# A change to a kernel

A Trainium2 kernel in raw Bass. Each change is traced through the code before it is run; then its result is given, and at the end why.

## The inputs

From the reference program:

~~~python
kernel_name = 'mk_perceiver_d1_seqx_r8_0be8db'
~~~

The reference program's inputs, by name, type and shape:

~~~text
x: float32 [1, 64, 512]
ctx_4096: float32 [1, 6272, 512]
L0_xattn_Wq: float32 [512, 4096]
L0_xattn_bq: float32 [4096]
L0_xattn_Wkv: float32 [512, 2048]
L0_xattn_bkv: float32 [2048]
L0_xattn_Wo: float32 [4096, 512]
L0_xattn_bo: float32 [512]
L0_attn_codes_attn: int32 [4, 512, 512]
L0_attn_scales_attn: float32 [4, 512, 8]
L0_attn_codes_gu: int32 [2, 1792, 512]
L0_attn_scales_gu: float32 [2, 1792, 8]
L0_attn_codes_down: int32 [512, 1792]
L0_attn_scales_down: float32 [512, 28]
L0_attn_lora_A_h: float32 [6, 16, 512]
L0_attn_lora_A_down: float32 [16, 1792]
L0_attn_lora_B_attn: float32 [4, 512, 16]
L0_attn_lora_B_gu: float32 [2, 1792, 16]
L0_attn_lora_B_down: float32 [512, 16]
L0_ffn_W_base: float32 [512, 512]
L0_ffn_b_base: float32 [512]
L0_ffn_enc0: float32 [32, 512]
L0_ffn_enc1: float32 [8, 512]
L0_ffn_coefs0: float32 [3, 512, 32]
L0_ffn_coefs1: float32 [3, 512, 8]
L0_ffn_mask0: bool [3, 512, 32]
L0_ffn_mask1: bool [3, 512, 8]
~~~

## The kernel

This version passes the check below. Parts that the changes do not touch are left out, as marked.

~~~python
from contextlib import ExitStack
import numpy as np
import concourse.bass as bass
from concourse import mybir
ALU = mybir.AluOpType
ACT = mybir.ActivationFunctionType
AX_X = mybir.AxisListType.X
F32 = mybir.dt.float32
F32R = mybir.dt.float32r
I32 = mybir.dt.int32
U16 = mybir.dt.uint16
U8 = mybir.dt.uint8
BF16 = mybir.dt.bfloat16
P = 128
HID = 512
KT = HID // P
TOK = 64
KEYS = 6272
D = 128
NKV = 8
G = 4
NH = NKV * G
ROWS = G * TOK
RT = ROWS // P
CT = 7
CHUNK = CT * P
NCH = KEYS // CHUNK
HALF = CHUNK // 2
SCALE = float(1.0 / np.sqrt(D))
FFN = 1792
FT = FFN // P
RANK = 16
R0, R1, NEXP = 32, 8, 3
RR = R0 + R1
QBLK = 64
NF4 = [-1.0, -0.6961928009986877, -0.5250730514526367, -0.39491748809814453, -0.28444138169288635,
       -0.18477343022823334, -0.09105003625154495, 0.0, 0.07958029955625534, 0.16093020141124725,
       0.24611230194568634, 0.33791524171829224, 0.44070982933044434, 0.5626170039176941,
       0.7229568362236023, 1.0]
TW = 512
def lines_above():
    return [(NF4[p + 1] - NF4[p], NF4[p] - (NF4[p + 1] - NF4[p]) * p) for p in (8, 10, 12, 14)]
def lines_below():
    slopes = [NF4[p] - NF4[p + 1] for p in (0, 2, 4)] + [(NF4[5] - NF4[7]) / 2.0]
    return [(a, -NF4[p] - a * p) for a, p in zip(slopes, (0, 2, 4, 6))]
LINES = lines_above() + lines_below()
ATT_TILES = 4 * KT
GU_COLS = 2 * FFN // TW
GU_TILES = KT * GU_COLS
NT = ATT_TILES + GU_TILES + FT
EXTRA = NT - NCH * NKV
PIECE = CHUNK // 4
PIECES = KT * (CHUNK // PIECE)
PT_TILES = 4
PLACES = 5
FIRST_WQ_PIECE = 5
def ctx_piece(s, pair, place):
    if s > 0:
        piece = PLACES * pair + place
    elif pair == 0:
        piece = (0, 1, PIECES, 2, 3)[place]
    else:
        piece = PLACES * pair + place - 1
    return piece if piece < PIECES and s < NCH - 1 else None
EPS = 1e-5
HIGHEST = 3.0e38
def split_matmuls(nc, out, hi, lo, rhi, rlo, start=True, stop=True):
    nc.tensor.matmul(out, hi, rhi, start=start, stop=False)
    nc.tensor.matmul(out, hi, rlo, start=False, stop=False)
    return nc.tensor.matmul(out, lo, rhi, start=False, stop=stop)
def wait_apart(eng, sem, value, passed):
    eng.wait_ge(sem, value)
    eng.sem_inc(passed, 1)
def perceiver_block(nc, x, ctx_t, wq, bq, wkv, bk, bv, wo, bo, codes, scales, lora_a, lora_a_down, lora_b,
                    lora_b_down, w_base, b_base, enc, coefs, mask, fourier, ident_in, out):
    with ExitStack() as top:
        def sem(name):
            return top.enter_context(nc.semaphore(name))
        where = {}
        def sb(stack, name, shape, dt):
            handle = stack.enter_context(nc.sbuf_tensor(name, shape, dt))
            where[name] = nc.sbuf_base - 4 * int(np.prod(shape[1:]))
            return handle
        def psum(stack, name, shape):
            return stack.enter_context(nc.psum_tensor(name, shape, F32))
        weights = nc.dram_tensor("expanded_weights", [NT - EXTRA, P, TW], F32).ap()
        ident = sb(top, "ident", [P, P], F32)
        acc = sb(top, "acc", [P, NKV, RT, D], F32)
        denom = sb(top, "denom", [P, NKV, RT], F32)
        mins = sb(top, "mins", [P, NKV, RT, 4], F32)
        bv_sb = sb(top, "bv_sb", [P, NKV], F32)
        phase1 = ExitStack()
        wkv_hi = sb(phase1, "wkv_hi", [P, KT, 2 * NKV * D], F32R)
        wkv_lo = sb(phase1, "wkv_lo", [P, KT, 2 * NKV * D], F32R)
        q_hi = sb(phase1, "q_hi", [P, NKV, ROWS], F32R)
        q_lo = sb(phase1, "q_lo", [P, NKV, ROWS], F32R)
        bk_sb = sb(phase1, "bk_sb", [P, NKV], F32)
        even_hi = sb(phase1, "ctx_even_hi", [P, KT, CHUNK], F32R)
        even_lo = sb(phase1, "ctx_even_lo", [P, KT, CHUNK], F32R)
        whole(nc, ctx_t, x, wq, bq, wkv, bk, bv, codes, scales, weights, wo, bo, lora_a, lora_a_down, lora_b, lora_b_down,
              w_base, b_base, enc, coefs, mask, fourier, ident_in, out, ident, acc, denom, mins, bk_sb, bv_sb, wkv_hi,
              wkv_lo, q_hi, q_lo, even_hi, even_lo, where, sem, sb, psum)
        phase1.close()
def whole(nc, ctx_t, x, wq, bq, wkv, bk, bv, codes, scales, weights, wo, bo, lora_a, lora_a_down, lora_b, lora_b_down,
          w_base, b_base, enc, coefs, mask, fourier, ident_in, out, ident, acc, denom, mins, bk_sb, bv_sb, wkv_hi,
          wkv_lo, q_hi, q_lo, even_hi, even_lo, where, sem, sb, psum):
    with ExitStack() as st:
        ctx_st = sb(st, "ctx_st", [P, PIECE], F32)
        ctx_hi = [even_hi, sb(st, "ctx_odd_hi", [P, KT, CHUNK], F32R)]
        ctx_lo = [even_lo, sb(st, "ctx_odd_lo", [P, KT, CHUNK], F32R)]
        v_hi = sb(st, "v_hi", [P, CT, 2 * D], F32R)
# ... lines 112 to 119 left out
        o_t = sb(st, "o_t", [P, ROWS], F32)
# ... lines 121 to 138 left out
        pt_psum, pt_rounded, pt_split = sem("pt_psum"), sem("pt_rounded"), sem("pt_split")
        o_psum, o_out, ot_psum, ot_added = sem("o_psum"), sem("o_out"), sem("ot_psum"), sem("ot_added")
        code_in, scale_in = sem("code_in"), sem("scale_in")
        code_narrow, offsets_ready = sem("code_narrow"), sem("offsets_ready")
# ... lines 143 to 146 left out
        NB = NCH * NKV
        ACT_LINES = ((2, 2), (5, 5), (1, 1), (4, 4))
        SPLIT_TILE = 4
        def value_tiles(i):
            if i in (0, NB - 2):
                return range(CT)
            if i in (1, NB - 1):
                return range(0)
            return range(SPLIT_TILE) if i % 2 == 0 else range(SPLIT_TILE, CT)
# ... lines 156 to 166 left out
        def v_use(s, h, t):
            return kv_number["v", (NKV * s + h) // 2, t]
        def k_use(s, h, c):
            return kv_number["k", NKV * s + h, c]
        LAST_KV = v_use(NCH - 1, NKV - 2, CT - 1)
        def v_bank(i, t):
            if i == NB - 2 and t >= SPLIT_TILE:
                return 1 - t % 2
            return t % 2
        LATE_QUERY = 6
        def query_place(h):
            return p_o[:, 0:TW // 2] if h < LATE_QUERY else p_ot[:, 0:TW // 2]
        def k_place(h, c):
            return p_s[:, 0, 0:HALF] if c == 0 else p_kv[:, h % 2, 0:HALF]
        def s_place(h, c, r):
            return p_s[:, r, 0:HALF] if c == 0 else p_kv[:, r if h % 2 == 0 else 1 - r, 0:HALF]
        RING_ODD = 6
        WB = RING_ODD + 4 * (NKV // 2)
        WO_SLOTS = NH // 2
        SLOTS = (NH + NT - EXTRA) // 2 + KT // 2
        ITEMS = SLOTS + KT // 2
        GU_FIRST = ATT_TILES
        GU_PAIRS = GU_COLS // 2
        GU_STEPS = GU_PAIRS + 1
        LAST = GU_COLS - 1
        UPPER = slice(TOK, 2 * TOK)
        LOWER = slice(0, TOK)
        FOUR = range(WO_SLOTS + 3 * KT // 2, WO_SLOTS + 3 * KT // 2 + KT // 2)
        AHEAD = ((0, 3), (3, 6), (6, 9), (9, 12), (12, 14), (14, 16), (16, 18), (18, 22))
        SUMMED = range(WO_SLOTS, WO_SLOTS + 3 * KT // 2)
        LAST_I = NB - 1
        def over(name, shape, place, skip=0):
            return nc.alloc_sbuf_tensor_at(name, shape, F32, offset=where[place] + skip)
        wkv_raw = over("wkv_raw", [P, KT, 2 * NKV * D], "wkv_lo")
        ctx_raw = over("ctx_raw", [P, KT, CHUNK], "ctx_even_lo")
# ... lines 202 to 217 left out
        ring_lo = over("ring_lo", [P, KT, 2 * NKV * D], "wkv_lo")
        def place_in_turn(place, tensors):
            got, skip = [], 0
            for name, shape in tensors:
                got.append(over(name, shape, place, skip))
                skip += -(-4 * int(np.prod(shape[1:])) // 32) * 32
            return got
# ... lines 225 to 245 left out
        WO_BANK, TURN_BANK, RANK_BANK, QKV_BANK, DOWN_BANK = 2, 3, 4, 5, 7
        GU_BANKS = (5, 6, 2)
# ... lines 248 to 254 left out
        q_psum, q_out, q_turned, q_biased = sem("q_psum"), sem("q_out"), sem("q_turned"), sem("q_biased")
# ... lines 256 to 263 left out
        HALF_COLS = [slice(i * TW // 2, (i + 1) * TW // 2) for i in range(2)]
        HALVES = (LOWER, UPPER)
# ... lines 266 to 275 left out
        def tile_quarters(n):
            m = n % WB
            if m < RING_ODD:
                return ring_odd[:, m].rearrange("p t (b c) -> p (t b) c", b=2)
            pair, which = divmod(m - RING_ODD, 4)
            slab = ring_hi if which % 2 == 0 else ring_lo
            first = (which // 2 * NKV + 2 * pair) * D
            return slab[:, :, first:first + 2 * D]
        def last_use(m):
            if m < RING_ODD:
                return v_use(NCH - 2, NKV - 2, CT - 1)
            pair, which = divmod(m - RING_ODD, 4)
            if which < 2:
                return k_use(NCH - 1, 2 * pair, 1)
            return v_use(NCH - 1, 2 * pair, CT - 1)
        def tile_of(n, j):
            return tile_quarters(n)[:, 2 * j:2 * j + 2]
        def as_quarters(bank):
            return bank.rearrange("p (b c) -> p b c", b=2)
        def tile_number(n, j):
            tile = 2 * n - NH - (KT if n > FOUR[-1] else 0)
            pair, k = divmod((tile - GU_FIRST) // 2, KT)
            if tile >= GU_FIRST and pair < GU_PAIRS:
                return GU_FIRST + 2 * KT * pair + KT * j + k
            return tile + j
        def tile_source(n, j):
# ... lines 302 to 308 left out
        SECOND_KEY = NKV
        def wkv_piece(slab, w):
            if w == 0 or w == SECOND_KEY:
                return slab[:, :, (w // NKV) * D:(w // NKV + 1) * D]
            first = (w % 2 * NKV + w // 2 * 2) * D
            return slab[:, :, first:first + 2 * D]
        def wkv_turn(w):
            return 2 if w == SECOND_KEY else w if w < 2 else w + 1
        FIRST_PARTS = ((0, 0, 1), (0, 1, 1), (1, 0, 2), (2, 0, 1), (2, 1, 1), (3, 0, 1), (3, 1, 1))
        FIRST_DONE = ((1, 2), (3, 3), (4, 5), (6, 7))
        def place_of(k):
            return 2 * (k % 2) + k // 2
        TURNS = ("z", "a", "y", "z2")
        def step(name):
            if name not in names:
                names[name] = sem(name)
            return names[name]
        block = st.enter_context(nc.Block())
        @block.sync
        def _(sp):
            def load_ctx(s, piece, first=False):
                if not first:
                    sp.wait_ge(ctx_split, PIECES * (s - 1) + piece)
                k, q = piece // 4, piece % 4
                sp.dma_start(ctx_st[:], ctx_t[s, k, :, q * PIECE:(q + 1) * PIECE]).then_inc(ctx_in, 16)
            def codes_of(n, first=False):
                if not first:
                    sp.wait_ge(code_narrow, n)
                sp.dma_start(code[:], codes[n]).then_inc(code_in, 16)
            def scales_of(n, first=False):
                if not first:
                    sp.wait_ge(scaled, n)
                for b in range(2):
                    sp.dma_start(scale[b * QBLK:(b + 1) * QBLK, :],
                                 scales[n, b].partition_broadcast(QBLK)).then_inc(scale_in, 16)
# ... lines 344 to 354 left out
            def tile_out(n):
                sp.wait_ge(scaled, n + 1)
                sp.dma_start(weights[n], slots[:, 3, :]).then_inc(weight_out, 16)
            def move_probs(i):
                if i > 0:
                    sp.wait_ge(pt_psum, 4 * i)
                for r in range(RT):
                    sp.wait_ge(exp_ready, 2 * i + 1 + r)
                    sp.dma_start(probs_r[:, r].bitcast(F32), probs[:, r]).then_inc(probs_moved, 16)
            def ring_slots(h):
                first, end = AHEAD[h]
                sp.wait_ge(kv_psum, max(last_use(m) for m in range(first, end)) + 1)
                for n in range(first, end):
                    load_slot(n)
            def load_wq(h):
                if h >= 2:
                    sp.wait_ge(q_psum, h - 1)
                sp.dma_start(wq_sb[h % 2][:], wq[:, :, h * TW:(h + 1) * TW]).then_inc(wq_in[h % 2], 16)
            def load_wkv(w):
                sp.dma_start(wkv_piece(wkv_raw, w), wkv_piece(wkv, w)).then_inc(wkv_in[w], 16)
# ... lines 375 to 387 left out
            def chunk(s, last):
                for pair in range(NKV // 2):
                    n = NKV * s + 2 * pair
                    start = n == 0
                    def load(place):
                        piece = ctx_piece(s, pair, place)
                        if piece is not None:
                            load_ctx(s + 1, piece, start and piece == 0)
                    end = last and pair == NKV // 2 - 1
                    if start:
                        load_wq(3)
# ... lines 399 to 427 left out
                    if last:
                        ring_slots(2 * pair)
                    if last and pair == 0:
                        for dst, src in ((co, coefs), (mk, mask)):
                            sp.dma_start(dst[:], src).then_inc(coef_in, 16)
# ... lines 433 to 436 left out
                    if end:
                        ring_slots(2 * pair + 1)
                        for dst, src in rows:
                            sp.dma_start(dst, src).then_inc(rows_in, 16)
# ... lines 441 to 451 left out
                    if last and not end:
                        ring_slots(2 * pair + 1)
            chunk(0, False)
            for s in range(1, NCH - 1):
# ... lines 456 to 469 left out
        def _(pool):
            def split_ctx(s, piece, half):
                n, k = PIECES * (s - 1) + piece, piece // 4
                keys = slice(piece % 4 * PIECE, (piece % 4 + 1) * PIECE)
                wait_apart(pool, ctx_rounded, n + 1, pool_passed)
                nc.gpsimd.tensor_tensor(ctx_lo[half][:, k, keys], ctx_st[:], ctx_hi[half][:, k, keys].bitcast(F32),
                                        ALU.subtract).then_inc(ctx_split, 1)
            def narrow(n, first=False):
                wait_apart(pool, code_in, 16 * (n + 1), pool_passed)
                if not first:
                    wait_apart(pool, act_lines, 4 * n, pool_passed)
                    wait_apart(pool, pool_lines, 4 * n, pool_passed)
                nc.gpsimd.tensor_copy(code16[:], code[:]).then_inc(code_narrow, 1)
            def line(j, slot):
                nc.gpsimd.tensor_scalar(slots[:, slot, :], code16[:], LINES[j][0], LINES[j][1], ALU.mult,
                                        ALU.add).then_inc(pool_lines, 1)
# ... lines 486 to 493 left out
            def last_lines(n):
                wait_apart(pool, merged, 6 * n + 2, pool_passed)
                line(7, 1)
                line(6, 3)
            def join(n):
# ... lines 499 to 505 left out
                if n == NB:
                    wait_apart(pool, w_used, WO_SLOTS + len(FOUR), pool_passed)
                place = slots[:, 3, :] if n < NB else extra[:, n - NB, :]
                nc.gpsimd.tensor_tensor(place, slots[:, 0, :], scale[:], ALU.mult).then_inc(scaled, 1)
            def sum_coefs():
                wait_apart(pool, coef_in, 32, pool_passed)
# ... lines 512 to 537 left out
            def chunk(s, par, last):
                for pair in range(NKV // 2):
                    n = NKV * s + 2 * pair
                    def split(place):
                        piece = ctx_piece(s, pair, place)
                        if piece is not None:
                            split_ctx(s + 1, piece, 1 - par)
                    if s == 0 and pair == 2:
                        wait_apart(pool, q_split, NKV, pool_passed)
                        nc.gpsimd.memset(acc[:, NKV // 2:NKV], 0.0).then_inc(cleared, 1)
                    if last and pair == 1:
                        sum_coefs()
                    end = last and pair == NKV // 2 - 1
                    last_lines(n)
                    narrow(n + 1)
                    split(0)
                    add_rowsum(n, 2 * pair)
                    split(1)
                    join(n)
# ... lines 557 to 560 left out
                    split(3)
                    add_rowsum(n + 1, 2 * pair + 1)
                    if end:
                        wait_apart(pool, kv_psum, LAST_KV + 1, pool_passed)
# ... lines 565 to 592 left out
        def _(pe):
            def project_keys(place, half, h, c, k):
                cols = slice(h * D, (h + 1) * D)
                keys = slice(c * HALF, (c + 1) * HALF)
                m = split_matmuls(nc, place, wkv_hi[:, k, cols], wkv_lo[:, k, cols],
                                  ctx_hi[half][:, k, keys], ctx_lo[half][:, k, keys],
                                  start=(k == 0), stop=(k == KT - 1))
                if k == KT - 1:
                    m.then_inc(kv_psum, 1)
            def turn_output(i):
                pe.wait_ge(o_out, i + 1)
                if i == 0:
                    pe.wait_ge(q_biased, NKV)
                else:
                    pe.wait_ge(ot_added, i)
                for r in range(RT):
                    m = nc.tensor.transpose(p_ot[:, r * D:(r + 1) * D], o_t[:, r * P:(r + 1) * P], ident[:])
                m.then_inc(ot_psum, 1)
            def turn_probs(i, c):
                if i < NB - 1:
                    pe.wait_ge(probs_moved, 32 * (i + 1))
                else:
                    pe.wait_ge(exp_ready, 2 * i + 2)
                if 4 * i + c >= 2:
                    pe.wait_ge(pt_split, 4 * i + c - 1)
                for t in range(2 * c, min(2 * c + 2, CT)):
                    for r in range(RT):
                        col = (t % 2) * ROWS + r * P
                        keys = slice(t * P, (t + 1) * P)
                        if i < NB - 1:
                            m = nc.tensor.transpose(p_t[:, c % 2, col:col + P].bitcast(F32R), probs_r[:, r, keys], ident_r[:])
                        else:
                            m = nc.tensor.transpose(p_t[:, c % 2, col:col + P], probs[:, r, keys], ident[:])
                m.then_inc(pt_psum, 1)
            def query_product(h):
                pe.wait_ge(wq_in[h % 2], 16 * (h // 2 + 1))
                if h >= LATE_QUERY:
                    pe.wait_ge(q_biased, h)
                elif h >= 1:
                    pe.wait_ge(q_out, h)
                for k in range(KT):
                    for i in range(2):
                        m = nc.tensor.matmul(query_place(h)[HALVES[i], :], xt[:, k], wq_sb[h % 2][:, k, HALF_COLS[i]],
                                             start=(k == 0), stop=(k == KT - 1))
                m.then_inc(q_psum, 1)
            def query_turn(h):
                pe.wait_ge(q_out, h + 1)
                if h >= 1:
                    pe.wait_ge(q_biased, h)
                for k in range(2):
                    m = nc.tensor.transpose(p_ot[:, ROWS + k * P:ROWS + (k + 1) * P], q_part[:, k * D:(k + 1) * D], ident[:])
                m.then_inc(q_turned, 1)
# ... lines 645 to 655 left out
            def value_tile(i, h, half, t):
                use = kv_number["v", i // 2, t]
                pe.wait_ge(scores_out, 4 * i + 4)
                pe.wait_ge(kv_split, use - 1)
                pair = h // 2 * 2
                cols = slice((NKV + pair) * D, (NKV + pair + 2) * D)
                for k in range(KT):
                    keys = slice(t * P, (t + 1) * P)
                    m = split_matmuls(nc, p_kv[:, v_bank(i, t), 0:2 * D], ctx_hi[half][:, k, keys],
                                      ctx_lo[half][:, k, keys], wkv_hi[:, k, cols], wkv_lo[:, k, cols],
                                      start=(k == 0), stop=(k == KT - 1))
                m.then_inc(kv_psum, 1)
            def weigh_values(i, first, last):
                if first == 0 and i > 0:
                    pe.wait_ge(o_out, i)
                pe.wait_ge(pt_split, 4 * i + (2 if last <= PT_TILES else 4))
                pe.wait_ge(kv_split, kv_number["v", i // 2, last - 1] + 1)
                d = slice((i % 2) * D, (i % 2 + 1) * D)
                for t in range(first, last):
                    m = split_matmuls(nc, p_o[:, 0:ROWS], v_hi[:, t, d], v_lo[:, t, d], pt_hi[:, t % PT_TILES],
                                      pt_lo[:, t % PT_TILES], start=(t == 0), stop=(t == CT - 1))
                if last == CT:
                    m.then_inc(o_psum, 1)
            used = [0]
            def next_slot():
                n = used[0]
                used[0] += 1
                pe.wait_ge(w_in[n % WB], 32 * (n // WB + 1))
                return n
# ... lines 685 to 691 left out
            def stream_apart(bank, lhs, first):
                n = next_slot()
                for j in range(2):
                    m = nc.tensor.matmul(as_quarters(bank[HALVES[j], :]), lhs, tile_of(n, j), start=first, stop=False)
                m.then_inc(w_used, 1)
            def turn(src, dst):
                for k in range(2):
                    m = nc.tensor.transpose(dst[:, k * P:(k + 1) * P], src[:, k * P:(k + 1) * P], ident[:])
                m.then_inc(step("turned"), 1)
            def mean_and_turn(n, src):
                pe.wait_ge(step("rows"), n + 1)
                nc.tensor.matmul(pb[RANK_BANK][:, 2 * P:2 * P + TOK], row_sums[:, n:n + 1].broadcast_to([P, P]),
                                 two_idents[:], start=True, stop=True).then_inc(step("mean_psum"), 1)
                turn(src, pb[TURN_BANK])
            def swap_moments(n):
                pe.wait_ge(step("moments"), n + 1)
                for i in range(2):
                    m = nc.tensor.matmul(pb[TURN_BANK][HALVES[i], 3 * P:3 * P + 6], ident[:, HALVES[1 - i]],
                                         stats[:, n, 0], start=True, stop=True)
                m.then_inc(step("swapped"), 1)
            def into_rank(dst, lhs, rhs, name):
                for k in range(len(lhs)):
                    m = nc.tensor.matmul(dst, lhs[k], rhs[k], start=(k == 0), stop=(k == len(lhs) - 1))
                m.then_inc(step(name), 1)
# ... lines 716 to 721 left out
                    m = nc.tensor.transpose(pb[h % 2][:, r * P:(r + 1) * P], acc[:, h, r, :], ident[:])
                m.then_inc(attn_turned, 1)
            def add_low_rank(bank, lhs, rhs):
                for i in range(2):
                    m = nc.tensor.matmul(bank[HALVES[i], 0:TW // 2], lhs, rhs[:, HALF_COLS[i]], start=False, stop=True)
                return m
            def project_out(h, half=None):
                pe.wait_ge(attn_t, h + 1)
                for g in range(0, G, 2) if half is None else (2 * half,):
                    stream(wo_psum, [ot[:, h, (g + j) * TOK:(g + j + 1) * TOK] for j in range(2)], h + g == 0,
                           h == NKV - 1 and g == G - 2)
            def next_keys(i, h, half, c):
                nh, nhalf = (h + 1, half) if h + 1 < NKV else (0, 1 - half)
                if c == 0:
                    pe.wait_ge(scores_out, 4 * i + 1)
                else:
                    pe.wait_ge(scores_out, 4 * i + 4)
                    pe.wait_ge(kv_split, kv_number["k", i, 1] - 1)
                for k in range(KT):
                    project_keys(k_place(h, c), nhalf, nh, c, k)
            def first_block(h, half):
                scores(0, h)
                query_product(1)
                pe.wait_ge(wkv_split, wkv_turn(1) + 1)
                for t in value_tiles(0):
                    if t == 0:
                        query_turn(1)
                    if t == 2:
                        query_product(2)
                    if t == 4:
                        query_turn(2)
                    if t == 5:
                        query_product(3)
                    value_tile(0, h, half, t)
                query_turn(3)
                query_product(4)
                pe.wait_ge(wkv_split, wkv_turn(SECOND_KEY) + 1)
                next_keys(0, h, half, 0)
                query_turn(4)
                query_product(5)
                next_keys(0, h, half, 1)
            def block_work(s, h, half):
                i = NKV * s + h
                scores(i, h)
                if i == 1:
                    query_turn(5)
                    pe.wait_ge(ident_r_in, 16)
                if i == 2:
                    query_product(7)
                turn_probs(i - 1, 0)
                turn_probs(i - 1, 1)
                if s == 0 and h + 1 < NKV:
                    pe.wait_ge(wkv_split, wkv_turn((h + 1) // 2 * 2) + 1)
                if h + 1 == NKV:
                    pe.wait_ge(ctx_split, PIECES * (s + 1))
                next_keys(i, h, half, 0)
                if i == 2:
                    query_turn(7)
                weigh_values(i - 1, 0, SPLIT_TILE)
                turn_probs(i - 1, 2)
                turn_probs(i - 1, 3)
                if i > 2:
                    turn_output(i - 2)
                if s == 0 and h % 2 == 0:
                    pe.wait_ge(wkv_split, wkv_turn(h + 1) + 1)
                for t in value_tiles(i)[:SPLIT_TILE]:
                    value_tile(i, h, half, t)
                if i == 2:
                    turn_output(0)
                next_keys(i, h, half, 1)
                if i == 1:
                    query_product(6)
                weigh_values(i - 1, SPLIT_TILE, CT)
                if i == 1:
                    query_turn(6)
                for t in value_tiles(i)[SPLIT_TILE:]:
                    value_tile(i, h, half, t)
            def last_block():
                i = NB - 1
                scores(i, NKV - 1)
                turn_probs(i - 1, 0)
                turn_probs(i - 1, 1)
                turn_output(i - 2)
                pe.wait_ge(scores_out, 4 * NB)
                turn_attention(0)
                turn_attention(1)
                project_out(0)
                weigh_values(i - 1, 0, SPLIT_TILE)
                turn_probs(i - 1, 2)
                turn_probs(i - 1, 3)
                project_out(1)
                weigh_values(i - 1, SPLIT_TILE, CT)
                turn_attention(2)
                turn_probs(i, 0)
                turn_attention(3)
                project_out(2)
                turn_output(i - 1)
                turn_probs(i, 1)
                turn_attention(4)
                project_out(3)
                weigh_values(i, 0, SPLIT_TILE)
                turn_probs(i, 2)
                turn_probs(i, 3)
                project_out(4)
            pe.wait_ge(cleared, 1)
            for _ in range(8):
                nc.tensor.matmul(p_t[:, 0, 0:2 * P], acc[:, 0, 0, :], acc[:, 0, :, :].rearrange("p r d -> p (r d)"),
                                 start=True, stop=True)
            pe.wait_ge(wkv_split, 1)
            for k in range(KT):
                for c in range(2):
                    pe.wait_ge(first_split, FIRST_DONE[k][c])
                    project_keys(k_place(NKV - 1, c), 0, 0, c, k)
                if k == 0:
                    pe.wait_ge(ident_in_sb, 16)
                    pe.wait_ge(xhat_ready, 1)
                    for kx in range(KT):
                        t = nc.tensor.transpose(p_ot[:, kx * TOK:(kx + 1) * TOK], xhat[:, kx * P:(kx + 1) * P],
                                                ident[0:TOK, 0:TOK])
                    t.then_inc(xt_psum, 1)
            pe.wait_ge(xt_ready, 1)
            query_product(0)
            query_turn(0)
            first_block(0, 0)
            for s in range(NCH):
# ... lines 847 to 860 left out
            project_out(5, 0)
            turn_output(NB - 1)
            project_out(5, 1)
            project_out(6)
# ... lines 865 to 963 left out
                if n == 3:
                    turn_gated(GU_PAIRS)
            low_down(0, FT - EXTRA)
            pe.wait_ge(step("h_t"), GU_STEPS)
            low_down(FT - EXTRA, FT).then_inc(step("low_d"), 1)
            pe.wait_ge(scaled, NT)
            for e in range(EXTRA):
                for i in range(2):
                    nc.tensor.matmul(down_psum[HALVES[i], 0:TW // 2], ht[:, FT - EXTRA + e],
                                     extra[:, e, HALF_COLS[i]], start=False, stop=False)
            pe.wait_ge(late_in, 16 * len(late))
            pe.wait_ge(step("e_d"), 1)
            add_low_rank(down_psum, e_d[:], lb_d[:]).then_inc(step("d_psum"), 1)
            mean_and_turn(1, xb)
            z2ts = [z2t[:, place_of(k)] for k in range(KT)]
            pe.wait_ge(step("copied"), TURNS.index("z2") + 1)
            for k in range(KT):
                for i in range(2):
                    m = nc.tensor.matmul(pb[RANK_BANK][i * TOK:i * TOK + RR, 0:TOK], en[:, k], z2ts[k], start=(k == 0),
                                         stop=(k == KT - 1))
            m.then_inc(step("low_f"), 1)
            swap_moments(1)
            for n in range(KT // 2):
                stream(wo_psum, z2ts[2 * n:2 * n + 2], n == 0)
            pe.wait_ge(step("e_f"), 1)
            pe.wait_ge(step("folded_out"), 1)
            for i in range(2):
                rank_rows = slice(i * TOK, i * TOK + RR)
                m = nc.tensor.matmul(wo_psum[HALVES[i], 0:TW // 2], e_f[rank_rows, :], w_four[rank_rows, :], start=False,
                                     stop=True)
            m.then_inc(step("f_psum"), 1)
        @block.scalar
        def _(act):
            def round_kv(use, dst, src, bias=None):
                act.wait_ge(kv_psum, use + 1)
                nc.scalar.activation(dst, src, ACT.Identity, bias=0.0 if bias is None else bias).then_inc(kv_rounded, 1)
            def round_keys(i, h, c):
                nh = (h + 1) % NKV
                round_kv(kv_number["k", i, c], k_hi[:, c * HALF:(c + 1) * HALF], k_place(h, c), bk_sb[:, nh:nh + 1])
            def round_values(i, t):
                round_kv(kv_number["v", i // 2, t], v_hi[:, t], p_kv[:, v_bank(i, t), 0:2 * D])
            def round_probs(i, c):
                act.wait_ge(pt_psum, 4 * i + c + 1)
                n, at = min(2, CT - 2 * c), 2 * c % PT_TILES
                nc.scalar.activation(pt_hi[:, at:at + n, :].rearrange("p t q -> p (t q)"),
                                     p_t[:, c % 2, 0:n * ROWS], ACT.Copy).then_inc(pt_rounded, 1)
            def output_out(i):
                act.wait_ge(o_psum, i + 1)
                nc.scalar.activation(o_t[:], p_o[:, 0:ROWS], ACT.Copy).then_inc(o_out, 1)
            def round_ctx(s, h, par, place):
                piece = ctx_piece(s, h // 2, place)
                if piece is None:
                    return
                if s == 0 and piece == FIRST_WQ_PIECE:
                    act.wait_ge(q_split, NKV)
                act.wait_ge(ctx_in, 16 * (PIECES * s + piece + 1))
                keys = slice(piece % 4 * PIECE, (piece % 4 + 1) * PIECE)
                nc.scalar.activation(ctx_hi[1 - par][:, piece // 4, keys], ctx_st[:], ACT.Copy).then_inc(ctx_rounded, 1)
            def lines(n, first=0, last=4):
                act.wait_ge(code_narrow, n + 1)
                for k, (j, slot) in enumerate(ACT_LINES[first:last], first):
                    if n >= 1:
                        if k < 3:
                            act.wait_ge(merged, 6 * (n - 1) + 3 + k)
                        else:
                            act.wait_ge(joined, n)
                    nc.scalar.activation(slots[:, slot, :], code16[:], ACT.Identity, bias=offsets[:, k:k + 1],
                                         scale=LINES[j][0]).then_inc(act_lines, 1)
            def load_table(function, place):
                nc.scalar.activation(spare[:, place:place + 1], ident[:, 0:1], function)
            def root(n):
                act.wait_ge(step("variance"), n + 1)
                nc.scalar.activation(mv[:, n, 3:4], mv[:, n, 2:3], ACT.Sqrt).then_inc(step("deviation"), 1)
            def divide(h):
                act.wait_ge(inverted, h + 1)
                act.wait_ge(ot_added, (NCH - 1) * NKV + h + 1)
                for r in range(RT):
                    m = nc.scalar.activation(acc[:, h, r, :], acc[:, h, r, :], ACT.Copy, scale=denom[:, h, r:r + 1])
                m.then_inc(divided, 1)
            def query_out(h):
                act.wait_ge(q_psum, h + 1)
                if h >= 1:
                    act.wait_ge(q_turned, h)
                nc.scalar.activation(q_part[:], query_place(h), ACT.Copy).then_inc(q_out, 1)
            def round_first(k, c, n):
                act.wait_ge(first_in[k], 16)
                keys = slice(c * HALF, (c + n) * HALF)
                nc.scalar.activation(even_hi[:, k, keys], ctx_raw[:, k, keys], ACT.Copy).then_inc(first_rounded, 1)
            def round_wkv(w):
                act.wait_ge(wkv_in[w], 16)
                nc.scalar.activation(wkv_piece(wkv_hi, w), wkv_piece(wkv_raw, w), ACT.Copy).then_inc(wkv_rounded, 1)
            def weigh(i, h, half, r):
                now = 0 if half else 3
                if r == 0:
                    act.wait_ge(max_ready, i + 1)
                    nc.scalar.activation(alpha[:, h % 4, :], drop, ACT.Exp).then_inc(alpha_ready, 1)
                nc.scalar.activation(probs[:, r, :], probs[:, r, :], ACT.Exp, bias=mins[:, h, r, now:now + 1],
                                     scale=-1.0, accum_out=rowsum[:, h % 4, r:r + 1]).then_inc(exp_ready, 1)
            def first_block():
                query_out(1)
                weigh(0, 0, 0, 0)
                round_values(0, 0)
                weigh(0, 0, 0, 1)
                for t in range(1, CT):
                    if t in (2, 5):
                        query_out(2 if t == 2 else 3)
                    round_values(0, t)
                    if t == 2:
                        round_ctx(0, 0, 0, 0)
                    if t == 3:
                        round_wkv(SECOND_KEY)
                    if t == 4:
                        round_wkv(2)
                query_out(4)
                round_keys(0, 0, 0)
                query_out(5)
                round_ctx(0, 0, 0, 1)
                round_keys(0, 0, 1)
                lines(1)
            def block_work(s, h, half, last):
                i = NKV * s + h
                if i >= 2:
                    output_out(i - 2)
                round_probs(i - 1, 0)
                round_probs(i - 1, 1)
                if i == 2:
                    query_out(7)
                weigh(i, h, half, 0)
                weigh(i, h, half, 1)
                round_keys(i, h, 0)
                if h % 2 == 0:
                    round_ctx(s, h, half, 0)
                round_probs(i - 1, 2)
                round_probs(i - 1, 3)
                if i == 1:
                    round_wkv(3)
                if h % 2 == 1:
                    round_ctx(s, h, half, 3)
                for n, t in enumerate(value_tiles(i)[:SPLIT_TILE]):
                    round_values(i, t)
                    if n == 1 and i < NKV - 2:
                        round_wkv(h + 2)
                    elif n == 1:
                        lines(i + 1, 0, 1)
                    if n == 2:
                        lines(i + 1, 0 if i < NKV - 2 else 1, 2)
                    if h % 2 == 0 and n == 2:
                        round_ctx(s, h, half, 1)
                if i == 1:
                    lines(i + 1, 0, 2)
                round_keys(i, h, 1)
                if i == 1:
                    query_out(6)
                for t in value_tiles(i)[SPLIT_TILE:]:
                    round_values(i, t)
                round_ctx(s, h, half, 2 if h % 2 == 0 else 4)
                if last and h >= 2:
                    divide(h - 2)
                lines(i + 1, 2, 4)
            def last_block():
                i = NB - 1
                output_out(i - 2)
                round_probs(i - 1, 0)
                round_probs(i - 1, 1)
                weigh(i, NKV - 1, 0, 0)
                weigh(i, NKV - 1, 0, 1)
                round_probs(i - 1, 2)
                round_probs(i - 1, 3)
                divide(NKV - 3)
                output_out(i - 1)
                for c in range(2):
                    round_probs(i, c)
                divide(NKV - 2)
                for c in range(2, 4):
                    round_probs(i, c)
            act.dma_start(wkv_piece(wkv_raw, 0), wkv_piece(wkv, 0)).then_inc(wkv_in[0], 16)
            for k in (1, 3):
                act.dma_start(ctx_raw[:, k], ctx_t[0, k]).then_inc(first_in[k], 16)
            act.dma_start(wkv_piece(wkv_raw, SECOND_KEY), wkv_piece(wkv, SECOND_KEY)).then_inc(wkv_in[SECOND_KEY], 16)
            round_wkv(0)
            act.wait_ge(var_ready, 1)
            nc.scalar.activation(mv0[:, 3:4], mv0[:, 2:3], ACT.Sqrt).then_inc(std_ready, 1)
            for k, c, n in FIRST_PARTS:
                round_first(k, c, n)
            act.wait_ge(offsets_ready, 1)
            nc.scalar.activation(alpha[:, 3, 0:1], offsets[:, 0:1], ACT.Exp)
            act.wait_ge(vecs_in, 48)
            for c in range(2):
                round_keys(-1, NKV - 1, c)
            round_wkv(1)
            query_out(0)
            lines(0)
            first_block()
# ... lines 1157 to 1165 left out
            root(0)
            act.wait_ge(w_used, WO_SLOTS + len(FOUR))
            nc.scalar.activation(w_four[:], pb[DOWN_BANK][:, 0:TW // 2], ACT.Copy, scale=0.5).then_inc(step("folded_out"), 1)
            load_table(ACT.Exp, 1)
            lines(NB + 1)
            for c in range(GU_STEPS):
                w = 2 * P if c < GU_PAIRS else P
                act.wait_ge(step("gu_psum"), c + 1)
                if c >= 2:
                    act.wait_ge(step("one_plus"), c - 1)
                nc.scalar.activation(gate[:, c % 2, 0, 0:w], pb[GU_BANKS[c % 3]][:, 0:w], ACT.Exp,
                                     scale=-1.0).then_inc(step("exp_gate"), 1)
            load_table(ACT.Sqrt, 2)
            root(1)
            act.wait_ge(step("final"), 1)
            act.dma_start(out[:, HALF_COLS[1]], res[UPPER, :]).then_inc(step("stored"), 16)
        @block.vector
        def _(dve):
# ... lines 1184 to 1190 left out
            def split_keys(i, h, c):
                nh, keys = (h + 1) % NKV, slice(c * HALF, (c + 1) * HALF)
                split_kv(kv_number["k", i, c], k_lo[:, keys], k_place(h, c), k_hi[:, keys], bk_sb[:, nh:nh + 1])
            def split_values(i, t):
                split_kv(kv_number["v", i // 2, t], v_lo[:, t], p_kv[:, v_bank(i, t), 0:2 * D], v_hi[:, t])
            def split_probs(i, c):
                dve.wait_ge(pt_rounded, 4 * i + c + 1)
                n, at = min(2, CT - 2 * c), 2 * c % PT_TILES
                nc.vector.tensor_tensor(pt_lo[:, at:at + n, :].rearrange("p t q -> p (t q)"),
                                        p_t[:, c % 2, 0:n * ROWS],
                                        pt_hi[:, at:at + n, :].rearrange("p t q -> p (t q)").bitcast(F32),
                                        ALU.subtract).then_inc(pt_split, 1)
            def add_output(i, h):
                dve.wait_ge(alpha_ready, i + 1)
                dve.wait_ge(ot_psum, i + 1)
                par = h % 4
                for r in range(RT):
                    m = nc.vector.scalar_tensor_tensor(acc[:, h, r, :], acc[:, h, r, :], alpha[:, par, r:r + 1],
                                                       p_ot[:, r * D:(r + 1) * D], ALU.mult, ALU.add)
                m.then_inc(ot_added, 1)
# ... lines 1211 to 1226 left out
            def larger(slot, other):
                nc.vector.tensor_tensor(slots[:, slot, :], slots[:, slot, :], slots[:, other, :], ALU.max).then_inc(merged, 1)
            def larger_or_zero(slot, other):
                nc.vector.scalar_tensor_tensor(slots[:, slot, :], slots[:, slot, :], 0.0, slots[:, other, :], ALU.max,
                                               ALU.max).then_inc(merged, 1)
            def merge(n, k):
                if k == 0:
                    dve.wait_ge(pool_lines, 4 * n + 1)
                    dve.wait_ge(act_lines, 4 * n + 3)
                    larger_or_zero(0, 1)
                elif k == 1:
                    dve.wait_ge(pool_lines, 4 * n + 2)
                    larger(2, 3)
                elif k == 2:
                    dve.wait_ge(merged, 6 * n + 2)
                    larger(0, 2)
                elif k == 3:
                    dve.wait_ge(act_lines, 4 * n + 4)
                    larger_or_zero(4, 5)
                elif k == 4:
                    dve.wait_ge(pool_lines, 4 * n + 4)
                    larger(3, 1)
                else:
                    dve.wait_ge(merged, 6 * n + 5)
                    larger(4, 3)
            def invert(h):
                dve.wait_ge(denom_summed, (NCH - 1) * NKV + h + 1)
                nc.vector.reciprocal(denom[:, h, :], denom[:, h, :]).then_inc(inverted, 1)
            def attention_t(h):
                dve.wait_ge(attn_turned, h + 1)
                nc.vector.tensor_scalar(ot[:, h, :], pb[h % 2][:, 0:ROWS], bv_sb[:, h:h + 1], None,
                                        ALU.add).then_inc(attn_t, 1)
            pairs = KT // 2
            def sum_quarters(n):
                return qkv_sum[:, 2 * n:2 * n + 2].rearrange("p t (b c) -> p (t b) c", b=2)
# ... lines 1262 to 1273 left out
            def sum_rows(n, dst, bank, other):
                nc.vector.scalar_tensor_tensor(dst[:], bank[:, 0:TW // 2], 1.0, other[:], ALU.mult, ALU.add,
                                               accum_out=row_sums[:, n:n + 1]).then_inc(step("rows"), 1)
# ... lines 1277 to 1294 left out
            def inverse(n):
                dve.wait_ge(step("deviation"), n + 1)
                nc.vector.reciprocal(mv[:, n, 2:3], mv[:, n, 3:4]).then_inc(step("inverse"), 1)
            def turned(name, dst, bank):
                dve.wait_ge(step("turned"), TURNS.index(name) + 1)
                nc.vector.tensor_copy(dst[:], bank[:, 0:KT * TOK].rearrange("p (k t) -> p k t", k=KT)).then_inc(
                    step("copied"), 1)
            def finish_query(h):
                dve.wait_ge(q_turned, h + 1)
                if h >= 1:
                    dve.wait_ge(q_split, h)
                for i in range(2):
                    m = nc.vector.tensor_tensor(q_f[:, i * P:(i + 1) * P].rearrange("p (k t) -> p k t", k=2),
                                                p_ot[:, ROWS:2 * ROWS].rearrange("p (k i t) -> p k i t", k=2, i=2)[:, :, i],
                                                bq_sb[:, G * h + 2 * i:G * h + 2 * i + 2].unsqueeze(2).broadcast_to(
                                                    [P, 2, TOK]), ALU.add)
                m.then_inc(q_biased, 1)
                dve.wait_ge(q_biased, h + 1)
                nc.vector.tensor_copy(q_hi[:, h], q_f[:]).then_inc(q_rounded, 1)
                dve.wait_ge(q_rounded, h + 1)
                nc.vector.tensor_tensor(q_lo[:, h], q_f[:], q_hi[:, h].bitcast(F32), ALU.subtract).then_inc(q_split, 1)
            def split_first(part, k, c, n):
                dve.wait_ge(first_rounded, part + 1)
                keys = slice(c * HALF, (c + n) * HALF)
                nc.vector.tensor_tensor(even_lo[:, k, keys], ctx_raw[:, k, keys], even_hi[:, k, keys].bitcast(F32),
                                        ALU.subtract).then_inc(first_split, 1)
            def split_wkv(w):
                dve.wait_ge(wkv_rounded, wkv_turn(w) + 1)
                nc.vector.tensor_tensor(wkv_piece(wkv_lo, w), wkv_piece(wkv_raw, w), wkv_piece(wkv_hi, w).bitcast(F32),
                                        ALU.subtract).then_inc(wkv_split, 1)
            def first_block():
                score_stats(0, 0, 0)
                for t in range(CT):
                    split_values(0, t)
                    if t < 6:
                        merge(0, t)
                    if t in (1, 3, 6):
                        finish_query({1: 1, 3: 2, 6: 3}[t])
                    if t == 3:
                        split_wkv(SECOND_KEY)
                    if t == 4:
                        split_wkv(2)
                split_keys(0, 0, 0)
                finish_query(4)
                split_keys(0, 0, 1)
            def block_work(s, h, half, last):
                i = NKV * s + h
                score_stats(i, h, half)
                split_probs(i - 1, 0)
                split_probs(i - 1, 1)
                merge(i, 0)
                if i == 1:
                    finish_query(5)
                merge(i, 1)
                split_keys(i, h, 0)
                merge(i, 2)
                if i == 2:
                    finish_query(7)
                split_probs(i - 1, 2)
                split_probs(i - 1, 3)
                if i == 1:
                    split_wkv(3)
                if i == 6:
                    dve.wait_ge(cleared, 2)
                if i > 2:
                    add_output(i - 2, (h - 2) % NKV)
                if last and h >= 2:
                    invert(h - 2)
                tiles = value_tiles(i)[:SPLIT_TILE]
                for n in range(3):
                    if n < len(tiles):
                        split_values(i, tiles[n])
                    merge(i, 3 + n)
                if 1 < i < NKV - 2:
                    split_wkv(h + 2)
                for t in tiles[3:]:
                    split_values(i, t)
                split_keys(i, h, 1)
                if i == 1:
                    finish_query(6)
                if i == 2:
                    add_output(0, 0)
                for t in value_tiles(i)[SPLIT_TILE:]:
                    split_values(i, t)
            def last_block():
                i = NB - 1
                score_stats(i, NKV - 1, 0)
                split_probs(i - 1, 0)
                split_probs(i - 1, 1)
                attention_t(0)
                attention_t(1)
                add_output(i - 2, NKV - 3)
                invert(NKV - 3)
                merge(i, 0)
                merge(i, 1)
                split_probs(i - 1, 2)
                split_probs(i - 1, 3)
                merge(i, 2)
                merge(i, 3)
                attention_t(2)
                split_probs(i, 0)
                attention_t(3)
                add_output(i - 1, NKV - 2)
                invert(NKV - 2)
                split_probs(i, 1)
                attention_t(4)
                merge(i, 4)
                split_probs(i, 2)
                split_probs(i, 3)
                merge(i, 5)
            dve.wait_ge(x_in, 16)
            nc.vector.bn_stats(stats0[:], x_in_sb[:]).then_inc(ln_step, 1)
            dve.wait_ge(ln_step, 1)
            nc.vector.bn_aggr(mv0[:, 0:2], stats0[:]).then_inc(ln_step, 1)
            dve.wait_ge(ln_step, 2)
            nc.vector.tensor_scalar(mv0[:, 2:3], mv0[:, 1:2], EPS, None, ALU.add).then_inc(var_ready, 1)
            split_wkv(0)
            dve.wait_ge(std_ready, 1)
            nc.vector.reciprocal(mv0[:, 2:3], mv0[:, 3:4]).then_inc(ln_step, 1)
            dve.wait_ge(ln_step, 3)
            nc.vector.tensor_scalar(xhat[:], x_in_sb[:], mv0[:, 0:1], mv0[:, 2:3], ALU.subtract,
                                    ALU.mult).then_inc(xhat_ready, 1)
            for part, (k, c, n) in enumerate(FIRST_PARTS):
                split_first(part, k, c, n)
                if part == 2:
                    dve.wait_ge(xt_psum, 1)
                    nc.vector.tensor_copy(xt[:], p_ot[:, 0:KT * TOK].rearrange("p (k t) -> p k t", k=KT)).then_inc(
                        xt_ready, 1)
            dve.wait_ge(vecs_in, 48)
            for c in range(2):
                split_keys(-1, NKV - 1, c)
            finish_query(0)
            split_wkv(1)
            dve.wait_ge(cleared, 1)
# ... lines 1429 to 1535 left out
def kernel(**inputs):
# ... lines 1537 to 1541 left out
    def k_tiles(m):
        return m.reshape(-1, P, m.shape[1]).transpose(1, 0, 2)
    def weight_tiles(m):
        o, i = m.shape
        return m.T.reshape(i // P, P, o // TW, TW).transpose(0, 2, 1, 3).reshape(-1, P, TW)
    def scale_tiles(m):
        o, b = m.shape
        return m.T.reshape(b // 2, 2, o // TW, TW).transpose(0, 2, 1, 3).reshape(-1, 2, TW)
    def all_tiles(f, att, gate_up, down):
        both = gate_up.reshape(2, GU_COLS, TW // 2, -1).transpose(1, 0, 2, 3).reshape(GU_COLS, TW, -1)
        return _np.concatenate([f(m) for m in att] + [f(m) for m in both] + [f(down)])
# ... lines 1553 to 1586 left out
    for name, m in laid.items():
        m = _np.ascontiguousarray(m)
        arrays[f"in_{name}"] = m
        args.append(nc.dram_tensor(f"in_{name}", m.shape, _mybir.dt.from_np(m.dtype), kind="ExternalInput").ap())
    args.append(nc.dram_tensor("out_x", (TOK, HID), _mybir.dt.float32, kind="ExternalOutput").ap())
# ... lines 1592 to 1595 left out
~~~

## The check

Each version is built for the chip and then run in the instruction-level simulator with its race detector on. The run must end, and the outputs must be finite and agree with the reference within bounds. A version can fail by a data race, a semaphore race, a deadlock, NaN or inf, wrong values, a read of memory that it has not written, or a refusal by the build. The simulator fills memory that was never written with NaN and refuses most reads of bytes that still belong to an earlier tile.

## Change 1, to the kernel above

~~~diff
--- before.py
+++ after.py
@@ -57,10 +57,10 @@
 def ctx_piece(s, pair, place):
     if s > 0:
         piece = PLACES * pair + place
-    elif pair == 0:
-        piece = (0, 1, PIECES, 2, 3)[place]
+    elif pair < 2:
+        piece = ((0, 1, PIECES, 2, 3), (4, PIECES, 5, 6, 7))[pair][place]
     else:
-        piece = PLACES * pair + place - 1
+        piece = PLACES * pair + place - 2
     return piece if piece < PIECES and s < NCH - 1 else None
 EPS = 1e-5
 HIGHEST = 3.0e38
@@ -767,7 +767,7 @@
                     query_turn(5)
                     pe.wait_ge(ident_r_in, 16)
                 if i == 2:
-                    query_product(7)
+                    query_turn(6)
                 turn_probs(i - 1, 0)
                 turn_probs(i - 1, 1)
                 if s == 0 and h + 1 < NKV:
@@ -776,7 +776,7 @@
                     pe.wait_ge(ctx_split, PIECES * (s + 1))
                 next_keys(i, h, half, 0)
                 if i == 2:
-                    query_turn(7)
+                    query_product(7)
                 weigh_values(i - 1, 0, SPLIT_TILE)
                 turn_probs(i - 1, 2)
                 turn_probs(i - 1, 3)
@@ -787,13 +787,13 @@
                 for t in value_tiles(i)[:SPLIT_TILE]:
                     value_tile(i, h, half, t)
                 if i == 2:
-                    turn_output(0)
+                    query_turn(7)
                 next_keys(i, h, half, 1)
                 if i == 1:
                     query_product(6)
                 weigh_values(i - 1, SPLIT_TILE, CT)
-                if i == 1:
-                    query_turn(6)
+                if i == 2:
+                    turn_output(0)
                 for t in value_tiles(i)[SPLIT_TILE:]:
                     value_tile(i, h, half, t)
             def last_block():
@@ -1086,13 +1086,13 @@
                     output_out(i - 2)
                 round_probs(i - 1, 0)
                 round_probs(i - 1, 1)
-                if i == 2:
-                    query_out(7)
                 weigh(i, h, half, 0)
                 weigh(i, h, half, 1)
                 round_keys(i, h, 0)
                 if h % 2 == 0:
                     round_ctx(s, h, half, 0)
+                if i == 2:
+                    query_out(7)
                 round_probs(i - 1, 2)
                 round_probs(i - 1, 3)
                 if i == 1:
@@ -1349,7 +1349,7 @@
                 split_keys(i, h, 0)
                 merge(i, 2)
                 if i == 2:
-                    finish_query(7)
+                    finish_query(6)
                 split_probs(i - 1, 2)
                 split_probs(i - 1, 3)
                 if i == 1:
@@ -1370,9 +1370,8 @@
                 for t in tiles[3:]:
                     split_values(i, t)
                 split_keys(i, h, 1)
-                if i == 1:
-                    finish_query(6)
                 if i == 2:
+                    finish_query(7)
                     add_output(0, 0)
                 for t in value_tiles(i)[SPLIT_TILE:]:
                     split_values(i, t)
~~~

### Trace

1. Hunks in order.
 - `ctx_piece`: for s=0, pair 1 becomes (4,None,5,6,7) and later pairs shift by one. Touches ctx_st, odd ctx, ctx_in, ctx_rounded, ctx_split.
 - PE i=2: `query_turn(6)` replaces `query_product(7)` at the head, product 7 goes after `next_keys(...,0)`, and turn 7 precedes `next_keys(...,1)`.
 - PE: `turn_output(0)` goes after the second `weigh_values`; `query_turn(6)` leaves i=1.
 - ACT i=2: `query_out(7)` goes after `round_ctx` place 0.
 - DVE: `finish_query(6)` takes the old place of 7 at i=2, and 7 goes after `split_keys(i, h, 1)`. All touch p_ot, q_part, q_f, q_psum, q_out, q_turned, q_biased, q_split.

2. Is every piece still produced once? PIECES = 4·4 = 16. Pair 0 gives 0,1,2,3; pair 1 gives 4,5,6,7; pair 2 gives 10+place-2 = 8..12; pair 3 gives 13,14,15, and 16,17 become None. All 16 appear in increasing order, so the counts 16·(piece+1) on ctx_in, n+1 on ctx_rounded and `PIECES * (s - 1) + piece` on ctx_split hold. s>0 is untouched.

3. Piece 15 moves from place 1 to place 2 of pair 3. PE at i=7 waits `ctx_split, PIECES * (s + 1)` = 16 before `next_keys(...,0)`. ACT rounds it at the end of block 6. SP's and Pool's place-2 lines are left out. For SP, pair 2 of the old code used place 2, where ACT waits for that load before the next block's `weigh`; a load behind `move_probs(5)` would already hang, so it precedes the odd `move_probs`. Pool's split(2) lies between `join(n)` and `split(3)`. Even `last_lines(7)` ahead of it needs only merged 44, from DVE's merges 0 and 1 of block 7, before `split_keys`. No cycle is shown.

4. p_ot, both halves in one bank. At i=1 product 6 waits q_biased 6, so `finish_query(5)` has finished reading; it writes columns 0:256. `query_out(6)` waits q_psum 7 and q_turned 6. At i=2 turn 6 waits q_out 7 and q_biased 6, so ACT has finished with the bank before columns 256:512 are written. `finish_query(6)` waits q_turned 7.

5. Product 7 waits q_biased 7, which closes DVE's read of turn 6. `query_out(7)` waits q_psum 8, and q_turned 7 before overwriting q_part. Turn 7 waits q_out 8 and q_biased 7. `turn_output(0)` waits o_out 1 and q_biased 8. Then `add_output(0, 0)` waits ot_psum 1, and `turn_output(1)` waits ot_added 1. The PSUM page of the Trainium skill asks for semaphore guarding by bank × quadrant, and each handover of p_ot has one. q_f is kept by q_split 6 and 7.

6. Can block 2 hang? PE product 7 needs `finish_query(6)`, which follows `split_keys(2,2,0)`; that needs ACT `round_keys(2,2,0)`, before `query_out(7)`, and PE `next_keys` c=0, before product 7. merge(2,0..2) needs act_lines 11, issued in block 1. ACT's piece 4 now precedes `query_out(7)`. If its load sat behind `move_probs(2)` (pt_psum 8), PE reaches `turn_probs(1,3)` without q_out 8: it needs q_biased 7, pt_split 6 and o_out 1, all from earlier instructions. This closes.

7. ACT at piece 5 waits q_split 8, now at the end of block 2. `finish_query(7)` follows `split_keys(2,2,1)`, whose `round_keys` precedes that wait. Turn 7 needs q_out 8, earlier on ACT. merge(2,3..5) needs act_lines 12, from block 1. `lines(3,2,4)` after it needs joined 3; Pool's `join(2)` precedes split(2), and split(1) is None. No cycle.

8. Does a moved ctx write meet query data? Piece 5 and later remain behind `q_split, NKV`, and Pool's low halves follow ctx_rounded. Piece 4 was formerly behind `query_out(7)` on ACT and now may be written while product 7 reads xt and wq_sb. `FIRST_WQ_PIECE = 5` places wq from piece 5 on. The addresses of xt, q_part and q_f are left out, so nothing printed shows an overlap; this remains a residual risk.

9. Late consumers: Pool's memset of acc[4:8] still waits q_split 8, and `turn_output(0)` still comes before `turn_output(1)` in block 3. The `scores` body is left out; heads 6 and 7 are used in blocks 6 and 7, well after block 2.

10. No fault follows from the printed lines. The riskiest new access is product 7 writing p_ot straight after DVE's read of turn 6, closed by `pe.wait_ge(q_biased, h)` with h=7; the unseen xt placement against piece 4 is the remaining doubt. A pass is forecast.

Verdict before the run: it passes the check (chance of passing: 77 in 100).

### Result

The version failed with a data race.

~~~text
RaceCondition: Single-core race (core 0)
WRITE(o_t) without proper synchronization with prior op READ(o_t) which is PE instruction #427, but this WRITE is only synchronized with PE instructions through #426.
Prior Instruction I-4066 :  PE Matmult wait:S[q_biased]>=8 out=[dt.float32@p_ot_set:[[512, 128], [1, 128]]] in=[dt.float32@ident_set:[[128, 128], [1, 128]], dt.float32@o_t_set:[[256, 128], [1, 128]]] start_tensor_calc=True stop_tensor_calc=True is_transpose=True tile_size=(128, 128) tile_position=(0, 0) 
Current Instruction I-12175 : ACT Activation wait:S[o_psum]>=2 out=[dt.float32@o_t_set:[[256, 128], [1, 256]]] in=[dt.float32@p_o_set:[[512, 128], [1, 256]], 0, 1, 0] func=ActivationFunctionType.Copy  update:S[o_out]++1
~~~

## Trying a fix

The message sets ACT's write of `o_t`, waiting `o_psum` >= 2, against a PE transpose reading `o_t` behind `q_biased` >= 8. The write is `output_out(1)` in block 3; the read is `turn_output(0)`. `output_out` has no wait on the transposes: it relies on PE queue order. `o_psum` reaches 2 at the last matmul of `weigh_values(1, SPLIT_TILE, CT)` in block 2, PE #426 by the message. Change 1 puts `turn_output(0)` after that call, so its first transpose is #427 and the count no longer covers it. From block 3 on, `turn_output(i - 2)` precedes the second `weigh_values`; `last_block` keeps this order too. A repair must place both transposes before the increment to 2. Swapping the two restores that order without a new wait, and keeps turn 7 before them.

~~~diff
--- before.py
+++ after.py
@@ -792,7 +792,7 @@
                 if i == 1:
                     query_product(6)
-                weigh_values(i - 1, SPLIT_TILE, CT)
                 if i == 2:
                     turn_output(0)
+                weigh_values(i - 1, SPLIT_TILE, CT)
                 for t in value_tiles(i)[SPLIT_TILE:]:
                     value_tile(i, h, half, t)
~~~

With `turn_output(0)` ahead of the increment, `o_psum` >= 2 covers both reads of `o_t`. The new risk is a cycle: PE now waits `q_biased` 8 before weighing. `finish_query(7)` needs turn 7 and `split_keys(2, 2, 1)`, whose matmuls precede that wait, and ACT reaches `round_keys(2, 2, 1)` before piece 5's `q_split` wait. No printed edge needs the later matmuls. Left-out loads and piece 15's new place remain the doubt; a pass is likely. Chance of passing: 86 in 100.

The patched version passed the check.

The run confirms that this order closes the fault and that no cycle follows; the patched version was not run on a chip. The patch cures it and gives up one move of the change: `turn_output(0)` no longer follows the second `weigh_values`, which now queues behind the `q_biased` 8 wait. "A repair must place both transposes before the increment to 2" is too strong: an ACT wait on `ot_psum` in `output_out` would also order them.

## Why change 1 failed

The PSUM page of the Trainium skill gives the rule: an increment fires when its own instruction completes, and matmuls complete in program order, so it covers earlier matmuls and no later one. Before the change, PE order protected `o_t` in this way: the transposes came before increments that ACT waits on ahead of its next write of `o_t`. These were the `kv_psum` increment of `next_keys(2, 2, half, 1)`, awaited in `round_keys(2, 2, 1)`, and `o_psum` to 2. Change 1 moved the transposes behind both.

The output on a chip could be wrong (not run): nothing ordered the pair, so head 0's output may be replaced by head 1's before it is turned. ACT's wait for `q_split` 8 at piece 5 does not cover `turn_output(0)`, since neither `finish_query(7)` nor any DVE work before it depends on `turn_output(0)`.

The trace in hindsight. Step 5 is where the fault was missed, though the waits it lists are right. It follows only the p_ot bank, q_part and q_f; `o_t`, which the moved transposes read, was never paired with its next writer. Step 1's list already lacks o_t and o_psum, although the third PE hunk moves `turn_output(0)` across the `weigh_values` that carries o_psum. Step 10 therefore named the wrong riskiest access, and its "No fault follows from the printed lines" was false.

The printed lines were enough: `m.then_inc(o_psum, 1)` when `last == CT`, `act.wait_ge(o_psum, i + 1)` followed by the write of `o_t[:]`, and the new order on PE. Setting i=1 in `output_out` is the test that was left out.

The counts in steps 2, 3 and 6 hold on recount: pieces 8 to 12 and 13 to 15, merged 44, pt_psum 8, act_lines 11. The doubt in step 8 was not confirmed: the patched version passes with piece 4 where the change put it.

To carry over. When an access is moved behind an instruction of its engine that carries a semaphore increment, list the waits on that increment. Check whether a conflicting access behind such a wait, to any buffer that the moved instruction reads or writes, is still ordered in some other way.
